# A change to a kernel

A Trainium2 kernel in raw Bass. Each change is traced through the code before it is run; then its result is given, and at the end why.

## The inputs

From the reference program:

~~~python
kernel_name = 'mk_xattn_ffn_d1_seqx_r2_1772a6'
~~~

The reference program's inputs, by name, type and shape:

~~~text
x: float32 [4, 2048, 512]
ctx_1024: float32 [4, 154, 512]
L0_xattn_Wq: float32 [1024, 512]
L0_xattn_Wk: float32 [512, 512]
L0_xattn_Wv: float32 [256, 512]
L0_xattn_Wo: float32 [512, 512]
L0_xattn_lam: float32 []
L0_xattn_g: float32 [512]
L0_ffn_ln1_g: float32 [512]
L0_ffn_ln1_b: float32 [512]
L0_ffn_w1: float32 [2048, 512]
L0_ffn_b1: float32 [2048]
L0_ffn_ln2_g: float32 [2048]
L0_ffn_ln2_b: float32 [2048]
L0_ffn_w2: float32 [512, 2048]
L0_ffn_b2: float32 [512]
~~~

## The kernel

This version passes the check below. Parts that the changes do not touch are left out, as marked.

~~~python
import math
from contextlib import ExitStack
import concourse.bass as bass
from concourse import mybir
F32 = mybir.dt.float32
F16 = mybir.dt.float16
ALU = mybir.AluOpType
ACT = mybir.ActivationFunctionType
AX = mybir.AxisListType
P = 128
D = 512
KD = D // P
BATCH, T, S = 4, 2048, 154
H, KV, DH = 16, 8, 32
HID = 2048
JH = HID // P
TB = 512
TT = TB // P
NBLK = BATCH * T // TB
BLK_PER_BATCH = T // TB
UNITS = 2 * H
KUNITS = 2 * KV
QM = UNITS * DH // P
UPT = P // DH
SR = S - P
SPAD = P + DH
STK = 3 * DH
STKM = STK + 2
# ... lines 29 to 32 left out
VSCALE = 16.0
OSCALE = PSCALE * VSCALE
EPS = 1e-5
LAMBDA_INIT = 0.8 - 0.6 * math.exp(-0.3 * 12)
UPB = 3
TBLK = -(-UNITS // UPB)
NT = TT * TBLK
ORDER = [m for p in range(QM // 2) for m in (p, p + QM // 2)]
ATTEND = [(w[0], int(w[1:] or 0)) for w in (
    "e2 g f2 y0 y1 s0 q0 z0 z1 y2 s1 v0 s2 h3 v1 s3 i3 v2 y3 s4 a0 v3 s5 q1 z2 v4 s6 a1 q2 v5 z3 s7 q3 v6 a2 v7 a3").split()]
QATT, QEARLY = 4, 7
FLAG = 3
NG = 3
XT_AT = {8: (0, 1), 10: (2, 3)}
# ... lines 47 to 56 stand in the diff
SIGNS_AHEAD = 3
# ... lines 58 to 64 stand in the diff
PAIR = 2 * UPT
QDMA = 3 * UPT * 16
def key_unit(slot):
    u = UPT * ORDER[slot // UPT] + slot % UPT
    return u // H * KV + (u % H) // (H // KV)
def maxima_beside(j):
    first = sum(MAXIMA_AT[:j])
    return list(range(first, first + MAXIMA_AT[j]))
def wait(eng, sem, c, per, k):
    if isinstance(c, int) and c * per + k <= 0:
        return
    eng.wait_ge(sem, c * per + k)
def build(nc, x, ctx, wq, wk, wv, wo, lam, g, ln1_g, ln1_b, w1, b1, ln2_g, ln2_b, w2, b2, out):
    x_blk = x.rearrange("b t d -> (b t) d").rearrange("(c s p) d -> c p s d", s=TT, p=P)
    out_blk = out.rearrange("b t d -> (b t) d").rearrange("(c s p) d -> c p s d", s=TT, p=P)
    k_store = nc.dram_tensor("k_store", (STKM, KUNITS, BATCH, SPAD), F16, kind="Internal").ap()
    v_store = nc.dram_tensor("v_store", (BATCH, P, KV * DH + QM // 2 * P), F32, kind="Internal").ap()
    VM = KV * DH
    with ExitStack() as es:
        def sb(name, shape, dt):
            return es.enter_context(nc.sbuf_tensor(name, shape, dt))
        def sem(name):
            return es.enter_context(nc.semaphore(name))
# ... lines 88 to 102 left out
        wqT_hi, wqT_lo = sb("wqT_hi", [P, KD, 2 * H * DH], F16), sb("wqT_lo", [P, KD, 2 * H * DH], F16)
        woT_hi, woT_lo = sb("woT_hi", [P, KD, D], F16), sb("woT_lo", [P, KD, D], F16)
        w1T, w2T = sb("w1T", [P, KD, HID], F16), sb("w2T", [P, JH, D], F16)
        ident, ident16, nident16 = sb("ident", [P, P], F32), sb("ident16", [P, P], F16), sb("nident16", [P, P], F16)
        ones, ones_rest = sb("ones", [P, P], F32), sb("ones_rest", [P, P], F16)
# ... lines 108 to 113 left out
        bias1, g2_col, b2ln_col, g_col, g1_col, b1ln_col = (
            vec_cols[:, at:at + n] for at, (_, n) in zip(vec_at, vec_src))
# ... lines 116 to 118 left out
        b1ln16 = sb("b1ln16", [P, KD, 2], F16)
        g2_row, out_const = sb("g2_row", [P, D], F32), sb("out_const", [P, D], F32)
        k_att = sb("k_att", [P, KUNITS, SPAD], F16)
        v_att = sb("v_att", [P, VM + QM // 2 * P], F32)
        stack_raw = sb("stack_raw", [P, UNITS * TB // 2], F32)
        stack = stack_raw[:].bitcast(F16).rearrange("p (u t) -> p u t", u=UNITS)
        ctxT = stack_raw[:, 0:KD * BATCH * S].rearrange("p (k b s) -> p k b s", k=KD, b=BATCH)
        o1 = KD * BATCH * S
# ... lines 127 to 129 left out
        NSTG = 5
        stage = stack_raw[:, o2:o2 + NSTG * D].rearrange("p (n d) -> p n d", n=NSTG)
        ARENA = 2 * 5 * TB + 3 * TT * D + JH * TB - TT * D
# ... lines 133 to 138 left out
        probs_raw = part(2 * 5 * TB)
        probs = probs_raw.rearrange("p (b n t) -> p b n t", b=2, n=5)
        x_in = probs_raw[:, 0:TT * D].rearrange("p (s d) -> p s d", s=TT)
        negmax = probs_raw[:, 6 * TB:6 * TB + TT * UNITS].rearrange("p (t u) -> p t u", t=TT)
        negmax16 = probs_raw[:, 6 * TB + TT * UNITS:6 * TB + TT * (UNITS + P // 2)].bitcast(F16).rearrange(
            "p (t e u) -> p t e u", t=TT, u=UNITS)
        xrows16 = part(KD * TB).bitcast(F16).rearrange("p (e k t) -> p e k t", e=2, k=KD)
        x_res_raw = part(TT * D)
        x_res = x_res_raw.rearrange("p (s d) -> p s d", s=TT)
        signs_late = x_res_raw.bitcast(F16).rearrange("p (n e t) -> p n e t", n=4, e=2)
        gg_raw = part(JH * TB)
        gg16 = gg_raw.bitcast(F16).rearrange("p (j e t) -> p j e t", j=JH, e=2)
        q32 = sb("q32", [P, 2, TB], F32)
        p16 = sb("p16", [P, 2, 2, TB], F16)
        p16_raw = p16[:].rearrange("p a b t -> p (a b t)").bitcast(F32)
        ln2_rows, pick = p16_raw[0:4, 2 * P:2 * P + D], p16_raw[0:4, 0:2 * P].rearrange("p (e n) -> p e n", e=2)
        rows16 = sb("rows16", [P, 2, KD, TB], F16)
        x_in0 = rows16[:].rearrange("p e k t -> p (e k t)").bitcast(F32).rearrange("p (s d) -> p s d", s=TT)
        attn16 = rows16
        q16 = sb("q16", [P, 2, 2, 2, TB], F16)
        q_pair = [q16[:, 0], q16[:, 1]]
        attn_raw = sb("attn_raw", [P, 9 * TB], F32)
        attn = attn_raw[:, 0:2 * TB].rearrange("p (b t) -> p b t", b=2)
        attn_sq = attn_raw[:, 2 * TB:4 * TB].rearrange("p (b t) -> p b t", b=2)
        o_first, l_first, cross_a, cross_b, l_prod = (attn_raw[:, n * TB:(n + 1) * TB] for n in range(4, 9))
        xhat = attn_raw[:, 0:TT * D].rearrange("p (s d) -> p s d", s=TT)
        gelu_t = attn_raw[:, 0:NG * TB].rearrange("p (b t) -> p b t", b=NG)
        gsq_t = attn_raw[:, NG * TB:2 * NG * TB].rearrange("p (b t) -> p b t", b=NG)
        acc = attn_raw[:, 2 * NG * TB:(2 * NG + 2) * TB].rearrange("p (e t) -> p e t", e=2)
        sq_acc = sb("sq_acc", [P, TB], F32)
        negmaxT = sq_acc[0:2 * UNITS, 0:TB // 2].bitcast(F16)
        signs = attn_raw[:, 0:8 * TB].bitcast(F16).rearrange("p (n e t) -> p n e t", n=8, e=2)
# ... lines 171 to 178 stand in the diff
        stats = sb("stats", [P, 2, TT, 6], F32)
        gate = sb("gate", [P, 1], F32)
        table = sb("table", [P, 2], F32)
        mv = sb("mv", [P, 2, TT, 2], F32)
        var = sb("var", [P, 4, TT], F32)
        rstd = sb("rstd", [P, 4, TT], F32)
        rms_scale = sb("rms_scale", [P, TT], F32)
        mean_g, meansq_g, var_g = sb("mean_g", [P, TT], F32), sb("meansq_g", [P, TT], F32), sb("var_g", [P, TT], F32)
        scale_g, shift_g = sb("scale_g", [P, TT], F32), sb("shift_g", [P, TT], F32)
        s_ident0, s_ident, s_consts = sem("ident_zero"), sem("ident_ready"), sem("consts_ready")
        s_vec, s_vect, s_vecc = sem("vectors_loaded"), sem("vectors_transposed"), sem("vectors_copied")
        s_w = [sem(f"ffn_weights_loaded{n}") for n in range(W_PIECES)]
        s_stage = [sem(f"stage_loaded{n}") for n in range(NSTG)]
        s_tile, s_tile_hi, s_tile_out = sem("tile_transposed"), sem("tile_hi"), sem("tile_out")
        s_gcol = sem("g_scaled")
        s_kv, s_k_hi, s_k_lo = sem("kv_product"), sem("k_hi"), sem("k_lo")
        s_kst, s_vst = sem("k_stored"), [sem("v_stored0"), sem("v_stored1")]
        s_krst, s_vnew = sem("key_rows_stored"), sem("v_new")
        s_krows, s_v0 = sem("key_rows"), sem("v_cleared")
        s_aabs = sem("abs_summed_by_scalar")
        s_abs, s_abssum, s_scale = sem("abs_summed"), sem("abs_total"), sem("scale_step")
        s_sign, s_ternT, s_ternC = sem("sign_ready"), sem("ternary_transposed"), sem("ternary_copied")
        s_b1ln, s_l2, s_pick, s_lnrow, s_lncopy, s_spread, s_bias, s_rows = (sem(n) for n in (
            "b1ln_split", "ln2_split", "pick_ready", "ln2_product", "ln2_copied", "ln2_spread", "bias_ready", "rows_ready"))
        s_xin, s_xres, s_katt, s_vatt = (sem(n) for n in (
            "x_in_loaded", "x_res_loaded", "k_att_loaded", "v_att_loaded"))
        s_st1, s_ag1, s_var1, s_rstd1, s_xhat1 = (sem(n) for n in (
            "ln1_stats", "ln1_aggr", "ln1_var", "ln1_rstd", "ln1_rows"))
        s_xt, s_xt_hi, s_xt_lo = sem("x_transposed"), sem("x_hi"), sem("x_lo")
        s_q, s_q_hi, s_q_lo = sem("q_product"), sem("q_hi"), sem("q_lo")
        s_pair_seen = sem("q_pair_seen")
        s_qst = [sem("even_pair_stacked"), sem("odd_pair_stacked")]
        s_t, s_tmax, s_nmhi, s_nmlo, s_nmt, s_nmc, s_nmst = (sem(n) for n in (
            "row_scores", "row_max", "negmax_hi", "negmax_lo", "negmax_transposed", "negmax_copied", "negmax_stacked"))
        s_s, s_p, s_r_hi, s_r_lo, s_pv, s_ol1, s_o2, s_ol2, s_inv, s_att = (sem(n) for n in (
            "scores", "probs", "rest_probs_hi", "rest_probs_lo", "values_done", "first_copied", "second_values_read", "second_read", "inverse_sum", "attn_ready"))
        s_q32, s_y, s_out, s_diff = sem("q_copied"), sem("ffn_out_read"), sem("out_ready"), sem("attn_unscaled")
        s_att_hi, s_att_lo, s_sq, s_sqsum = sem("attn_hi"), sem("attn_lo"), sem("attn_square"), sem("attn_square_sum")
        s_rms, s_var2, s_rstd2, s_rsc = sem("rms_sum"), sem("rms_var"), sem("rms_rstd"), sem("rms_scaled")
        s_wo, s_mid, s_st2, s_ag2, s_var3, s_rstd3, s_xhat2 = (sem(n) for n in (
            "out_projected", "mid_ready", "ln2_stats", "ln2_aggr", "ln2_var", "ln2_rstd", "ln2_rows"))
        s_ht, s_ht_hi, s_ht_lo = sem("h_transposed"), sem("h_hi"), sem("h_lo")
        s_f1, s_gelu, s_gsq, s_gg_hi, s_gg_lo, s_acc = (sem(n) for n in (
            "hidden", "gelu", "gelu_square", "gelu_hi", "gelu_lo", "gelu_summed"))
        s_f2, s_sums, s_gln, s_rstd4, s_const = (sem(n) for n in (
            "ffn_out", "gelu_sums", "gelu_ln_step", "gelu_rstd", "const_added"))
        s_stored = [sem(f"out_stored{tt}") for tt in range(TT)]
        s_gstep, s_gscaled = sem("gelu_ln_small_step"), sem("gelu_ln_scaled")
        tiles = [(ctx[b, r:r + n, :], n, "ctx", (b, r)) for b in range(BATCH) for r, n in ((0, P), (P, SR))]
        tiles += [(wk[r * P:(r + 1) * P, :], P, "wk", r) for r in range(D // P)]
        tiles += [(wv[r * P:(r + 1) * P, :], P, "wv", r) for r in range(VM // P)]
        tiles += [(wo[r * P:(r + 1) * P, :], P, "wo", r) for r in range(KD)]
        tiles += [(wq[r * P:(r + 1) * P, :], P, "wq", r) for r in range(QM)]
        N_KV_TILES = 2 * BATCH + D // P + VM // P
        KGRP = [(m, pair) for m in range(KUNITS * DH // P) for pair in range(BATCH // 2)]
        NTERN = 2 * JH
        NVEC = len(vec_src) + 2
        T_KEYS, T_VALUES = 2 * BATCH + D // P, N_KV_TILES + 2
        TERN_BANK = (0, 1, 2, 4)
        VEC_AT = N_KV_TILES - 3
        def keys_beside(n):
            return [g for g in range(len(KGRP)) if T_KEYS + g // 2 == n]
        def values_beside(n):
            return [b for b in range(BATCH) if T_VALUES + b == n]
# ... lines 243 to 250 left out
        def w1_region(r0, r1):
            if r1 <= 10:
                return arena[:, r0 * D:r1 * D]
            if r1 <= 14:
                return x_res_raw[:, (r0 - 10) * D:(r1 - 10) * D]
            return p16_raw[:, (r0 - 14) * D:(r1 - 14) * D]
        def weight_piece(g):
            n1 = len(W1_CUTS) - 1
            if g < n1:
                r0, r1 = W1_CUTS[g], W1_CUTS[g + 1]
                dst = w1_region(r0, r1)
                return dst, dst.rearrange("p (r d) -> p r d", d=D), w1.rearrange("(r p) d -> p r d", p=P)[:, r0:r1, :], (0, g)
            r = g - n1
            dst = gg_raw[:, r * HID:(r + 1) * HID]
            return dst, dst, w2.rearrange("(r p) h -> r p h", p=P)[r], (1, r)
        def natural(n):
            if n < JH:
                return w1_region(n, n + 1), 0
            q, r = divmod(n - JH, KD)
            return gg_raw[:, r * HID + q * D:r * HID + (q + 1) * D], 1
        def sign_pair(n):
            return signs[:, (n + 4) % 8] if n < JH else signs_late[:, n % 4]
# ... lines 273 to 284 stand in the diff
                        sp.wait_ge(s_tile, n - NSTG + 1)
                    sp.dma_start(stage[0:rows, n % NSTG, :], src).then_inc(s_stage[n % NSTG], 16)
                    if n == VEC_AT:
                        for at, (src, n_rows) in zip(vec_at, vec_src):
                            sp.dma_start(vec_rows[at:at + n_rows, :], src.rearrange("(k p) -> k p", p=P)).then_inc(s_vec, 16)
                        sp.dma_start(neglam[:], lam.rearrange("(a b) -> a b", a=1).broadcast_to([P, 1])).then_inc(s_vec, 16)
                        sp.dma_start(out_const[:], b2.rearrange("(a d) -> a d", a=1).broadcast_to([P, D])).then_inc(s_vec, 16)
                    if n == N_KV_TILES - 1:
                        load_x_in(0)
# ... lines 294 to 309 stand in the diff
                    sp.wait_ge(s_vst[half], 16 * BATCH // 2)
                load_keys(0)
                load_values(0)
            def load_keys(b):
                if b:
                    wait(sp, s_s, b * BLK_PER_BATCH, 2 * QM, 0)
                sp.dma_start(k_att[0:STKM], k_store[:, :, b, :]).then_inc(s_katt, 16)
            def load_values(b):
                if b:
                    wait(sp, s_pv, b * BLK_PER_BATCH, QM, 0)
                sp.dma_start(v_att[:], v_store[b]).then_inc(s_vatt, 16)
            def load_x_in(c):
                wait(sp, s_xt, c, TT, 0)
                if c >= 2:
                    wait(sp, s_pv, c - 1, QM, 0)
                sp.dma_start(x_in if c else x_in0, x_blk[c]).then_inc(s_xin, 16)
            def load_x_res(c, tt):
                if c:
                    wait(sp, s_stored[tt], c, 16, 0)
                sp.dma_start(x_res[:, tt, :], x_blk[c][:, tt, :]).then_inc(s_xres, 16)
            def stack_queries(c, p, before):
                wait(sp, s_q_lo, c, QM, 2 * p + 2)
                if before is not None:
                    sp.sem_inc(s_pair_seen, 1)
                    wait(sp, s_s, before, 2 * QM, 4 * p + 4)
                for i in range(UPT):
                    slots = stack[:, PAIR * p:PAIR * (p + 1), :].rearrange("p (n i) t -> p n i t", n=2)
                    for c3, e in enumerate((0, 1, 0)):
                        sp.dma_start(slots[DH * c3:DH * c3 + DH, :, i, :],
                                     q_pair[p % 2][DH * i:DH * i + DH, :, e, :]).then_inc(s_qst[p % 2], 16)
            def stack_maxima(c):
                wait(sp, s_nmc, c, 1, 1)
                for e in range(2):
                    sp.dma_start(stack[STK + e:STK + e + 1, :, :],
                                 negmaxT[UNITS * e:UNITS * (e + 1), :]).then_inc(s_nmst, 16)
            def store(c, tt):
                wait(sp, s_out, c, TT, tt + 1)
                sp.dma_start(out_blk[c][:, tt, :], x_res[:, tt, :]).then_inc(s_stored[tt], 16)
            def iteration(i):
# ... lines 349 to 354 left out
                if i == 0:
                    for p in range(QATT // 2):
                        stack_queries(1, p, 0)
                    sp.wait_ge(s_ternT, NTERN)
# ... lines 359 to 371 left out
            for p in range(QM // 2):
                if p == 2:
                    sp.wait_ge(s_sign, 4)
# ... lines 375 to 381 left out
            for tt in range(TT):
                sp.wait_ge(s_stored[tt], NBLK * 16)
        @block.gpsimd
        def _(pool):
# ... lines 386 to 399 left out
            def q_lo(c, n):
                wait(pool, s_q_hi, c, QM, n + 1)
                pair = q_pair[n // 2 % 2]
                pool.tensor_tensor(pair[:, n % 2, 1, :], q32[:, n % 2, :], pair[:, n % 2, 0, :],
# ... lines 404 to 452 left out
                        q_lo(i + 1, n)
                for j in range(JH):
                    if j:
                        sum_gelu(i, j)
            setup()
            power(0, s_var1, s_rstd1, 0)
            for what, n in POOL_PROLOGUE:
                if what == "s":
                    power(0, s_var1, s_rstd1, n)
                elif what == "q":
                    q_lo(0, n)
            for i in range(NBLK):
                iteration(i)
            add_constant(NBLK - 1, range(TT))
# ... lines 467 to 472 stand in the diff
                    act.wait_ge(s_tile, n + 1)
                    bank = ps[:, n % 4, :].rearrange("p (k r) -> p k r", k=KD)
                    if kind == "ctx":
                        b, r = at
                        act.copy(ctxT[:, :, b, r:r + rows], bank[:, :, 0:rows]).then_inc(s_tile_hi, 1)
                    elif kind in ("wk", "wv"):
                        dst = wkT if kind == "wk" else wvT
                        act.copy(dst[:, :, at * P:(at + 1) * P], bank).then_inc(s_tile_hi, 1)
                    elif kind == "wq":
                        act.mul(wqT_hi[:, :, at * P:(at + 1) * P], bank, WSCALE).then_inc(s_tile_hi, 1)
                    else:
                        act.wait_ge(s_gcol, 1)
                        for k in range(KD):
                            ins = act.activation(woT_hi[:, k, at * P:(at + 1) * P], bank[:, k, :], ACT.Identity,
                                                 scale=g_col[:, k:k + 1])
                        ins.then_inc(s_tile_hi, 1)
                    for g in keys_beside(n):
                        m, pair = KGRP[g]
                        act.wait_ge(s_kv, g + 1)
                        if g == 0:
# ... lines 493 to 498 stand in the diff
                g = SUMS_BY_ACT[n]
                src, _, _, (w, col) = weight_piece(g)
                words = W1_CUTS[g + 1] * D - W1_CUTS[g] * D if w == 0 else HID
                act.wait_ge(s_w[g], 16)
                done = sum(at < n for at in SUMS_BY_ACT)
# ... lines 504 to 512 stand in the diff
                    wait(act, s_xt, c, TT, tt + 1)
                    act.copy(xrows16[:, 0, :, tt * P:(tt + 1) * P],
                             ps[:, x_bank(c, tt), :].rearrange("p (k t) -> p k t", k=KD)).then_inc(s_xt_hi, 1)
# ... lines 516 to 521 stand in the diff
                    wait(act, s_qst[p % 2], c, QDMA * QM // 4, QDMA * (p // 2))
                act.mul(q32[:, n % 2, :], ps[:, query_bank(c, n), :], 1.0 / WSCALE).then_inc(s_q32, 1)
                wait(act, s_q32, c, QM, n + 1)
                act.copy(q_pair[p % 2][:, n % 2, 0, :], q32[:, n % 2, :]).then_inc(s_q_hi, 1)
            def copy_first(c, gi):
                if gi % 2:
                    return
                wait(act, s_pv, c, QM, gi + 1)
                wait(act, s_ol2, c, KD, gi // 2)
                if gi == 0:
                    wait(act, s_sums, c, 1, 0)
                act.copy(o_first, ps[:, B_O, :])
                act.copy(l_first, ps[:, B_L, :]).then_inc(s_ol1, 1)
            def exponentials(c, gi):
                buf = gi % 2
# ... lines 537 to 573 left out
            def ternary_copy(n):
                act.wait_ge(s_ternT, n + 1)
                dst, src = ternary_out(n)
                act.copy(dst, src).then_inc(s_ternC, 1)
# ... lines 578 to 592 left out
                if ahead:
                    for n in range(QATT, QEARLY):
                        q_hi(i + 1, n)
                load_table(ACT.Gelu)
                h_hi(i)
                if ahead:
                    for n in range(QEARLY, QM):
                        q_hi(i + 1, n)
                for j in range(JH):
                    gelu(i, j)
                    if ahead2 and j in XT_AT:
                        x_hi(i + 2, XT_AT[j])
                load_table(ACT.Exp)
            setup()
# ... lines 607 to 614 stand in the diff
                    q_hi(0, n)
            for i in range(NBLK):
                iteration(i)
        @block.vector
        def _(dve):
            def vector_columns():
                dve.wait_ge(s_vec, 16 * NVEC)
                dve.wait_ge(s_vect, 1)
                dve.tensor_copy(vec_cols[:], ps[:, 7, 0:NV]).then_inc(s_vecc, 1)
                dve.wait_ge(s_vecc, 1)
                dve.tensor_scalar(g_col, g_col, WSCALE, None, ALU.mult)
                dve.tensor_scalar(neglam[:], neglam[:], -1.0, None, ALU.mult).then_inc(s_gcol, 1)
            def setup():
                dve.memset(ones[:], 1.0)
                dve.memset(ones_rest[:], 0.0)
                dve.memset(krows, MSCALE)
# ... lines 631 to 636 stand in the diff
                    dve.memset(ones_rest[DH * i:DH * i + SR, DH * i:DH * i + DH], 1.0 / PSCALE)
                dve.memset(krows[:, :, S:SPAD], 0.0).then_inc(s_krows, 2)
                dve.wait_ge(s_ident, 2)
                dve.tensor_scalar(nident16[:], ident[:], -1.0, None, ALU.mult)
                dve.tensor_copy(ident16[:], ident[:]).then_inc(s_consts, 1)
                for n, (_, rows, kind, at) in enumerate(tiles):
                    bank = ps[:, n % 4, :].rearrange("p (k r) -> p k r", k=KD)
                    if n == N_KV_TILES - 1:
                        vector_columns()
                    if kind == "wq":
                        dve.wait_ge(s_tile_hi, n + 1)
                        cols = slice(at * P, (at + 1) * P)
                        dve.scalar_tensor_tensor(wqT_lo[:, :, cols], bank, WSCALE, wqT_hi[:, :, cols],
                                                 ALU.mult, ALU.subtract).then_inc(s_tile_out, 1)
                    elif kind == "wo":
                        dve.wait_ge(s_tile_hi, n + 1)
                        cols = slice(at * P, (at + 1) * P)
                        for k in range(KD):
                            ins = dve.scalar_tensor_tensor(woT_lo[:, k, cols], bank[:, k, :], g_col[:, k:k + 1],
                                                           woT_hi[:, k, cols], ALU.mult, ALU.subtract)
                        ins.then_inc(s_tile_out, 1)
                    for g in keys_beside(n):
                        m, pair = KGRP[g]
                        dve.wait_ge(s_k_hi, g + 1)
                        src = ps[:, 4 + g % 2, 0:2 * S].rearrange("p (b s) -> p b s", b=2)
                        dve.tensor_tensor(k16[:, m, 1, 2 * pair:2 * pair + 2, 0:S], src,
                                          k16[:, m, 0, 2 * pair:2 * pair + 2, 0:S], ALU.subtract).then_inc(s_k_lo, 1)
                    if n in SUMS_BY_DVE:
                        weight_sum(n)
                    if n == N_KV_TILES + 2:
                        ln1_stats(0)
                    if n == N_KV_TILES + 3:
# ... lines 669 to 678 stand in the diff
                            if e:
                                dve.wait_ge(s_vnew, 9 * b + 5)
                            for i in range(UPT):
                                rows = slice(DH * i, DH * i + SR)
                                src = bank[rows, VM:2 * VM].rearrange("p (m e d) -> p m e d", e=2, d=DH)[:, :, i // 2, :]
                                hi, lo = (v_new[b][rows, VM:].bitcast(F16).rearrange(
                                    "p (h m e d) -> p h m e d", h=2, e=UPT, d=DH)[:, h, :, i, :] for h in range(2))
                                if e == 0:
                                    dve.tensor_scalar(hi, src, VSCALE, None, ALU.mult).then_inc(s_vnew, 1)
                                else:
                                    dve.scalar_tensor_tensor(lo, src, VSCALE, hi, ALU.mult, ALU.subtract).then_inc(s_vnew, 1)
            def weight_sum(n):
                g = SUMS_BY_DVE[n]
                src, _, _, (w, col) = weight_piece(g)
# ... lines 693 to 700 stand in the diff
                ins.then_inc(s_l2, 1)
                dve.wait_ge(s_b1ln, 1)
                dve.tensor_tensor(b1ln16[:, :, 1], b1ln_col, b1ln16[:, :, 0], ALU.subtract).then_inc(s_b1ln, 1)
                dve.wait_ge(s_l2, 1)
                for e, col in ((0, g2_col), (1, b2ln_col)):
                    ins = dve.tensor_tensor(ln2_16[:, e, 1, :], col[:], ln2_16[:, e, 0, :], ALU.subtract)
                ins.then_inc(s_l2, 1)
                dve.wait_ge(s_abssum, 1)
                dve.tensor_reduce(wtotal[:], ps[:, 4, 0:2 * (len(W1_CUTS) - 1)].rearrange("p (w c) -> p w c", w=2), AX.X,
                                  ALU.add).then_inc(s_scale, 1)
                dve.wait_ge(s_scale, 1)
                dve.tensor_scalar(wmean[:], wtotal[:], 1.0 / (HID * D), EPS, ALU.mult, ALU.max).then_inc(s_scale, 1)
                dve.wait_ge(s_scale, 2)
                dve.reciprocal(wscale[:], wmean[:]).then_inc(s_scale, 1)
                dve.wait_ge(s_scale, 3)
                dve.reciprocal(wstep[:], wscale[:]).then_inc(s_scale, 1)
                dve.wait_ge(s_kst, 16 * 3 * KUNITS // UPT)
# ... lines 718 to 726 stand in the diff
                    dve.wait_ge(s_ternT, n - 3)
                dve.tensor_scalar(pair[:, 0, :], src, wscale[:, w:w + 1], 0.5, ALU.mult, ALU.is_gt)
                dve.tensor_scalar(pair[:, 1, :], src, wscale[:, w:w + 1], -0.5, ALU.mult, ALU.is_lt).then_inc(s_sign, 1)
            def bias_vector():
                dve.wait_ge(s_bias, 1)
                dve.tensor_copy(bias_sums[:, 0, :], ps[:, 3, 0:2 * JH]).then_inc(s_bias, 1)
                parts = bias_sums[:, 0, :].rearrange("p (j e) -> p j e", e=2)
                dve.wait_ge(s_bias, 2)
                dve.tensor_tensor(bias_sums[:, 1, 0:JH], parts[:, :, 0], parts[:, :, 1], ALU.add).then_inc(s_bias, 1)
                dve.wait_ge(s_bias, 3)
                dve.scalar_tensor_tensor(bias1, bias_sums[:, 1, 0:JH], wstep[:, 0:1], bias1, ALU.mult,
                                         ALU.add).then_inc(s_bias, 1)
            def output_vectors(j):
                if j == VECTORS_AT[0]:
# ... lines 741 to 771 left out
            def x_lo(c, tts=range(TT)):
                for tt in tts:
                    wait(dve, s_xt_hi, c, TT, tt + 1)
                    cols = slice(tt * P, (tt + 1) * P)
                    dve.tensor_tensor(xrows16[:, 1, :, cols], ps[:, x_bank(c, tt), :].rearrange("p (k t) -> p k t", k=KD),
                                      xrows16[:, 0, :, cols], ALU.subtract).then_inc(s_xt_lo, 1)
# ... lines 778 to 792 left out
            def copy_maxima(c):
                wait(dve, s_nmt, c, 1, 1)
                wait(dve, s_nmst, c, 32, 0)
                dve.tensor_copy(negmaxT, ps[0:2 * UNITS, B_O, 0:TB // 2].bitcast(F16)).then_inc(s_nmc, 1)
# ... lines 797 to 822 left out
            def mid_rows(c):
# ... lines 824 to 830 left out
                def mid(half):
                    for tt in (2 * half, 2 * half + 1):
# ... lines 833 to 835 left out
                def variances(half):
                    tts = slice(2 * half, 2 * half + 2)
                    for tt in (2 * half, 2 * half + 1):
                        wait(dve, s_mid, c, TT, tt + 1)
                        dve.bn_stats(stats[:, 1, tt, :], x_res[:, tt, :]).then_inc(s_st2, 1)
                    wait(dve, s_st2, c, TT, 2 * half + 2)
                    dve.memset(gate[:], 0.0)
                    for tt in (2 * half, 2 * half + 1):
                        ins = dve.bn_aggr(mv[:, 1, tt, :], stats[:, 1, tt, :])
                    ins.then_inc(s_ag2, 1)
                    wait(dve, s_ag2, c, 2, half + 1)
# ... lines 847 to 936 left out
            for what, n in DVE_PROLOGUE:
# ... lines 938 to 963 left out
        def _(pe):
            def setup():
                pe.wait_ge(s_ident, 2)
                for n, (_, rows, kind, at) in enumerate(tiles):
                    pe.wait_ge(s_stage[n % NSTG], 16 * (n // NSTG + 1))
                    if n >= 4:
                        pe.wait_ge(s_tile_hi, n - 3)
                        lo_read = sum(t[2] in ("wq", "wo") for t in tiles[:n - 3])
                        if lo_read:
                            pe.wait_ge(s_tile_out, lo_read)
                    for k in range(KD):
                        ins = pe.transpose(ps[:, n % 4, k * P:k * P + rows], stage[0:rows, n % NSTG, k * P:(k + 1) * P],
                                           ident[0:rows, 0:rows])
                    ins.then_inc(s_tile, 1)
                    if n == N_KV_TILES - 1:
                        pe.wait_ge(s_vec, 16 * NVEC)
                        pe.transpose(ps[:, 7, 0:NV], vec_rows, ident[0:NV, 0:NV]).then_inc(s_vect, 1)
                    for g in keys_beside(n):
                        m, pair = KGRP[g]
                        if g == 0:
                            pe.wait_ge(s_tile_hi, T_KEYS)
                        if g >= 2:
                            pe.wait_ge(s_k_lo, g - 1)
# ... lines 987 to 990 left out
                    for b in values_beside(n):
                        if b == 0:
                            pe.wait_ge(s_tile_hi, N_KV_TILES)
                            pe.wait_ge(s_vecc, 1)
                        if b >= 2:
                            pe.wait_ge(s_vnew, 9 * (b - 1))
# ... lines 997 to 999 left out
                        for k in range(KD):
                            for i in range(UPT):
                                ins = pe.matmul(bank[DH * i:DH * i + SR, VM:2 * VM], ctxT[:, k, b, P:S], wvT[:, k, :],
# ... lines 1003 to 1005 left out
                pe.wait_ge(s_vnew, 9 * BATCH)
                pe.wait_ge(s_tile_hi, len(tiles))
                pe.wait_ge(s_tile_out, sum(t[2] in ("wq", "wo") for t in tiles))
                pe.wait_ge(s_k_lo, len(KGRP))
            def weight_totals():
                pe.wait_ge(s_abs, len(SUMS_BY_DVE))
                pe.wait_ge(s_aabs, len(SUMS_BY_ACT))
                pe.matmul(ps[:, 4, 0:2 * (len(W1_CUTS) - 1)], ones[:], wabs[:].rearrange("p w c -> p (w c)"), start=True,
                          stop=True).then_inc(s_abssum, 1)
            def ternary(n):
                pe.wait_ge(s_sign, n + 1)
                if n >= JH:
                    pe.wait_ge(s_ternC, n)
                elif n >= 4:
                    pe.wait_ge(s_ternC, n - 3)
                else:
                    pe.wait_ge(s_xt_lo, min(n + 1, TT - 1))
                pair, bank = sign_pair(n), ternary_bank(n)
                for k in range(KD):
                    cols = slice(k * P, (k + 1) * P)
                    pe.matmul(ps[:, bank, cols], pair[:, 0, cols], ident16[:], start=True, stop=False)
                    ins = pe.matmul(ps[:, bank, cols], pair[:, 1, cols], nident16[:], start=False, stop=True)
                ins.then_inc(s_ternT, 1)
            def bias_vector():
                pe.wait_ge(s_ternC, JH)
                wait(pe, s_q32, 0, QM, QM)
                pe.wait_ge(s_b1ln, 2)
                for j in range(JH):
                    for k in range(KD):
                        ins = pe.matmul(ps[:, 3, 2 * j:2 * j + 2], w1T[:, k, j * P:(j + 1) * P], b1ln16[:, k, :],
                                        start=(k == 0), stop=(k == KD - 1))
                ins.then_inc(s_bias, 1)
            def output_vectors(j):
                if j == VECTORS_AT[1]:
                    pe.wait_ge(s_ternC, NTERN)
                    pe.wait_ge(s_l2, 2)
                    wait(pe, s_q32, 1, QM, QM)
                    for n in range(JH):
                        ins = pe.matmul(ps[0:4, 1, :], ln2_16[:, :, :, n].rearrange("p e h -> p (e h)"), w2T[:, n, :],
                                        start=(n == 0), stop=(n == JH - 1))
                    ins.then_inc(s_lnrow, 1)
                elif j == VECTORS_AT[3]:
                    pe.wait_ge(s_lncopy, 1)
# ... lines 1049 to 1052 left out
            def split_product(dst, w_hi, w_lo, r_hi, r_lo, first, last):
                pe.matmul(dst, w_hi, r_hi, start=first, stop=False)
                pe.matmul(dst, w_hi, r_lo, start=False, stop=False)
                return pe.matmul(dst, w_lo, r_hi, start=False, stop=last)
            def x_transposes(c, tts=range(TT)):
                for tt in tts:
                    if c < 2:
                        wait(pe, s_xt_lo, c, TT, 0)
                    elif tt < 2:
                        wait(pe, s_q32, c - 1, QM, QM)
                    else:
                        wait(pe, s_xt_lo, c, TT, tt - 1)
# ... lines 1065 to 1071 left out
            def queries(c, n):
                m = ORDER[n]
                wait(pe, s_xt_lo, c, TT, TT)
                if c == 0:
                    if n >= 2:
                        wait(pe, s_q32, c, QM, n - 1)
# ... lines 1078 to 1080 left out
                elif 2 <= n < 4:
                    wait(pe, s_q32, c, QM, n)
# ... lines 1083 to 1086 left out
                elif n == 7:
                    wait(pe, s_q32, c, QM, 6)
# ... lines 1089 to 1093 left out
            def row_scores(c, tb):
# ... lines 1095 to 1103 left out
                for w, u in enumerate(range(u0, u1)):
                    ins = pe.matmul(ps[:, row_bank(c, tb), w * S:(w + 1) * S], stack[0:STK, u, tt * P:(tt + 1) * P],
                                    k_att[0:STK, key_unit(u), 0:S], start=True, stop=True)
                ins.then_inc(s_t, 1)
            def transpose_maxima(c):
                wait(pe, s_nmlo, c, 1, 1)
                for tt in range(TT):
                    ins = pe.transpose(ps[:, B_O, 0:TB // 2].bitcast(F16)[:, tt * P:(tt + 1) * P],
                                       negmax16[:, tt, :, :].rearrange("p e u -> p (e u)"), ident16[:])
                ins.then_inc(s_nmt, 1)
            def scores(c, gi):
                if gi == 0:
# ... lines 1116 to 1119 left out
                    if c < NBLK - 1:
                        wait(pe, s_xt_lo, c + 1, TT, TT)
                else:
                    wait(pe, s_p, c, 2 * QM, 2 * gi)
                for i in range(UPT):
                    u = UPT * gi + i
                    ins = pe.matmul(ps[:, i, :], k_att[0:STKM, key_unit(u), 0:P], stack[0:STKM, u, :], start=True, stop=True)
                    if i == 1:
                        ins.then_inc(s_s, 1)
                for i in range(UPT):
                    u = UPT * gi + i
                    ins = pe.matmul(ps[DH * i:DH * i + DH, B_SREST, :], k_att[0:STKM, key_unit(u), P:SPAD],
                                    stack[0:STKM, u, :], start=True, stop=True)
                ins.then_inc(s_s, 1)
            def values(c, gi):
# ... lines 1135 to 1143 left out
                for i in range(UPT):
                    kv = (UPT * m + i) // (H // KV)
                    pe.matmul(ps[DH * i:DH * i + DH, b_o, :], v_att[:, kv * DH:(kv + 1) * DH], probs[:, buf, i, :],
# ... lines 1147 to 1149 left out
                if gi == 0 and c < NBLK - 1:
                    wait(pe, s_q32, c + 1, QM, 1)
                for i in range(UPT):
                    pe.matmul(ps[DH * i:DH * i + DH, b_l, :], ones[:, 0:DH], probs[:, buf, i, :], start=True, stop=False)
                wait(pe, s_r_lo, c, QM, gi + 1)
                v_hi, v_lo = (v_att[:, VM:].bitcast(F16).rearrange("p (h n) -> p h n", h=2)[:, h, m * P:(m + 1) * P]
# ... lines 1156 to 1173 left out
            def h_transposes(c):
                if c == 0:
                    pe.wait_ge(s_ternC, NTERN)
                if c < NBLK - 1:
                    wait(pe, s_q32, c + 1, QM, 5)
# ... lines 1179 to 1206 left out
            def ffn_step(c, j, banks):
                wait(pe, s_gg_lo, c, JH, j + 1)
                for tt, bank in enumerate(banks):
# ... lines 1210 to 1222 left out
            def iteration(i):
                ahead, ahead2 = i < NBLK - 1, i < NBLK - 2
                tiles_done = queries_done = 0
                for what, n in ATTEND if i else FIRST:
                    if what == "s":
                        scores(i, n)
                    elif what == "w":
                        if queries_done > 1:
                            wait(pe, s_q32, 1, QM, queries_done)
# ... lines 1232 to 1246 left out
                    elif what == "q" and ahead:
                        if i == 0 and n:
                            pe.wait_ge(s_ternC, JH + tiles_done)
# ... lines 1250 to 1272 left out
                        output_vectors(j)
                    for tb in beside[:2]:
                        row_scores(i + 1, tb)
                    if j >= FLAG:
                        ffn_step(i, j - FLAG, banks)
                    for tb in beside[2:]:
                        row_scores(i + 1, tb)
                    if ahead2 and j in XT_AT:
                        x_transposes(i + 2, XT_AT[j])
                for j in range(JH - FLAG, JH):
                    ffn_step(i, j, banks)
            setup()
            for what, n in PE_PROLOGUE:
                if what == "t":
# ... lines 1287 to 1293 stand in the diff
                elif what == "a":
                    weight_totals()
                elif what == "b":
                    bias_vector()
                elif what == "m":
                    for tt in range(TT):
                        row_scores(0, n * TT + tt)
                elif what == "n":
                    transpose_maxima(0)
            for i in range(NBLK):
                iteration(i)
            gelu_sums(NBLK - 1)
    return nc
_INS = ["x", "ctx_1024", "L0_xattn_Wq", "L0_xattn_Wk", "L0_xattn_Wv", "L0_xattn_Wo", "L0_xattn_lam", "L0_xattn_g",
        "L0_ffn_ln1_g", "L0_ffn_ln1_b", "L0_ffn_w1", "L0_ffn_b1", "L0_ffn_ln2_g", "L0_ffn_ln2_b", "L0_ffn_w2",
        "L0_ffn_b2"]
def kernel(**inputs):
# ... lines 1311 to 1321 left out
    out = nc.dram_tensor("out", (BATCH, T, D), F32, kind="ExternalOutput").ap()
    build(nc, *args, out)
    return run_bass_kernel_spmd(nc, [arrays], core_ids=[0]).results[0]["out"]
~~~

## The check

Each version is built for the chip and then run in the instruction-level simulator with its race detector on. The run must end, and the outputs must be finite and agree with the reference within bounds. A version can fail by a data race, a semaphore race, a deadlock, NaN or inf, wrong values, a read of memory that it has not written, or a refusal by the build. The simulator fills memory that was never written with NaN and refuses most reads of bytes that still belong to an earlier tile.

## Change 1, to the kernel above

~~~diff
--- before.py
+++ after.py
@@ -47,10 +47,10 @@
 def tokens(text):
     return [(w[0], int(w[1:])) for w in text.split()]
 PE_PROLOGUE = tokens("x0 q0 q1 a0 q2 t0 t1 t2 q3 t3 t4 t5 q4 t6 t7 m0 q5 t8 t9 m1 q6 t10 m2 t11 q7 m3 t12 m4 t13 m5 t14 "
-                     "m6 t15 m7 m8 m9 m10 b0 x1 n0")
-DVE_PROLOGUE = tokens("x0 a0 t0 t1 t2 t3 t4 t5 t6 t7 t8 m0 t9 t10 m1 t11 m2 t12 m3 t13 m4 t14 s1 m5 t15 r1 m6 m7 m8 m9 m10 "
-                      "n0 b0 x1 n1")
-ACT_PROLOGUE = tokens("x0 q0 q1 a0 q2 t0 t1 t2 q3 t3 t4 t5 q4 t6 t7 q5 t8 t9 q6 t10 t11 q7 t12 t13 t14 t15 x1")
+                     "m6 t15 m7 x1 m8 m9 m10 b0 n0")
+DVE_PROLOGUE = tokens("x0 a0 t0 t1 t2 t3 t4 t5 t6 t7 t8 m0 t9 t10 m1 t11 m2 t12 m3 t13 m4 t14 s1 m5 t15 r1 m6 m7 m8 x1 m9 m10 "
+                      "n0 b0 n1")
+ACT_PROLOGUE = tokens("x0 q0 q1 q2 t0 t1 t2 q3 t3 t4 t5 q4 t6 t7 q5 t8 t9 q6 t10 t11 q7 t12 t13 t14 t15 x1")
 POOL_PROLOGUE = tokens("q0 q1 q2 q3 q4 q5 q6 s1 q7")
 FIRST = tokens("q0 w0 s0 w1 s1 w2 v0 w3 s2 w4 v1 w5 s3 w6 v2 w7 s4 w8 a0 v3 w9 s5 w10 v4 q1 s6 a1 v5 q2 s7 q3 w11 v6 w12 a2 w13 "
                "v7 w14 a3 w15")
@@ -58,7 +58,7 @@
 W1_CUTS, W2_PIECES = (0, 4, 8, 10, 14, 16), 4
 W_PIECES = len(W1_CUTS) - 1 + W2_PIECES
 LOADS_AT = {14: (0,), 15: (1,), 16: (2, 3), 17: (4, 5), 18: (6,), 19: (7,), 20: (8,)}
-SUMS_BY_ACT, SUMS_BY_DVE = {17: 0, 19: 2, 20: 4, 22: 5, JH * 2: 7}, {18: 1, 20: 3, JH * 2: 6, JH * 2 + 1: 8}
+SUMS_BY_ACT, SUMS_BY_DVE = {17: 0, 19: 2, 20: 4, 22: 5, 24: 7}, {18: 1, 20: 3, 23: 6, 25: 8}
 VECTORS_AT = (1, 2, 3, 5, 6)
 MAXIMA_AT = (1, 2, 2) + (3,) * (JH - 3)
 TLAST = JH - 1
@@ -171,8 +171,10 @@
         k16 = attn_raw[:, 0:KV * BATCH * SPAD // 2].bitcast(F16).rearrange(
             "p (m e b s) -> p m e b s", m=KUNITS // UPT, e=2, b=BATCH)
         vec_rows = sq_acc[0:NV, 0:P]
-        v_new = [attn_raw[:, at:at + 3 * TB // 2] for at in (6 * TB, 15 * TB // 2, 0, 3 * TB // 2)]
-        v_first, v_second = attn_raw[:, 6 * TB:], attn_raw[:, 0:3 * TB]
+        v_first = attn_raw[:, 6 * TB:]
+        v_new = [v_first[:, 0:3 * TB // 2], v_first[:, 3 * TB // 2:],
+                 q32[:].rearrange("p b t -> p (b t)")[:, 0:3 * TB // 2],
+                 q16[:, 1].rearrange("p a b t -> p (a b t)").bitcast(F32)[:, 0:3 * TB // 2]]
         bias_sums = attn_raw[:, 8 * TB:8 * TB + 4 * JH].rearrange("p (e j) -> p e j", e=2)
         krows = k_att[0:2]
         ln2_16 = sb("ln2_16", [P, 2, 2, JH], F16)
@@ -273,12 +275,6 @@
         block = es.enter_context(nc.Block())
         @block.sync
         def _(sp):
-            def store_keys(m):
-                sp.wait_ge(s_k_lo, 2 * m + 2)
-                for c3, e in enumerate((0, 0, 1)):
-                    dst = k_store[DH * c3:DH * c3 + DH, UPT * m:UPT * m + UPT, :, :]
-                    sp.dma_start(dst.rearrange("d u b s -> u d (b s)"), k16[:, m, e, :, :].rearrange(
-                        "p b s -> p (b s)")).then_inc(s_kst, 16)
             def setup():
                 for n, (src, rows, _, _) in enumerate(tiles):
                     if n >= NSTG:
@@ -294,16 +290,6 @@
                     for piece in LOADS_AT.get(n, ()):
                         _, dst, src, _ = weight_piece(piece)
                         sp.dma_start(dst, src).then_inc(s_w[piece], 16)
-                    if n == N_KV_TILES:
-                        sp.wait_ge(s_krows, 2)
-                        for b in range(BATCH):
-                            sp.dma_start(k_store[STK:STKM, :, b, :], krows).then_inc(s_krst, 16)
-                    if 0 <= n - T_KEYS - NSTG < KUNITS // UPT:
-                        store_keys(n - T_KEYS - NSTG)
-                    b = n - T_VALUES - NSTG
-                    if 0 <= b < BATCH:
-                        sp.wait_ge(s_vnew, 9 * b + 9)
-                        sp.dma_start(v_store[b], v_new[b]).then_inc(s_vst[b % 2], 16)
                 sp.wait_ge(s_krst, 16 * BATCH)
                 sp.wait_ge(s_kst, 16 * 3 * KUNITS // UPT)
                 for half in range(2):
@@ -467,6 +453,15 @@
             power(3, s_gln, s_rstd4, NBLK - 1)
         @block.scalar
         def _(act):
+            def store_keys(m):
+                act.wait_ge(s_k_lo, 2 * m + 2)
+                for c3, e in enumerate((0, 0, 1)):
+                    dst = k_store[DH * c3:DH * c3 + DH, UPT * m:UPT * m + UPT, :, :]
+                    act.dma_start(dst.rearrange("d u b s -> u d (b s)"), k16[:, m, e, :, :].rearrange(
+                        "p b s -> p (b s)")).then_inc(s_kst, 16)
+            def store_values(b):
+                act.wait_ge(s_vnew, 9 * b + 9)
+                act.dma_start(v_store[b], v_new[b]).then_inc(s_vst[b % 2], 16)
             def setup():
                 act.wait_ge(s_consts, 1)
                 for n, (_, rows, kind, at) in enumerate(tiles):
@@ -493,6 +488,14 @@
                             act.wait_ge(s_v0, 1)
                         src = ps[:, 4 + g % 2, 0:2 * S].rearrange("p (b s) -> p b s", b=2)
                         act.copy(k16[:, m, 0, 2 * pair:2 * pair + 2, 0:S], src).then_inc(s_k_hi, 1)
+                    if n == T_KEYS:
+                        act.wait_ge(s_krows, 2)
+                        for b in range(BATCH):
+                            act.dma_start(k_store[STK:STKM, :, b, :], krows).then_inc(s_krst, 16)
+                    if 0 <= n - T_KEYS - 1 < KUNITS // UPT:
+                        store_keys(n - T_KEYS - 1)
+                    if 0 <= n - T_VALUES - 2 < BATCH:
+                        store_values(n - T_VALUES - 2)
                     if n in SUMS_BY_ACT:
                         weight_sum(n)
             def weight_sum(n):
@@ -504,9 +507,6 @@
                 if done:
                     act.wait_ge(s_aabs, done)
                 abs_out = q16[:, 0].rearrange("p a b t -> p (a b t)")[:, 0:words]
-                if n not in range(len(tiles)):
-                    act.wait_ge(s_kst, 16 * 3 * KUNITS // UPT)
-                    abs_out = attn_raw[:, 4 * TB:6 * TB].bitcast(F16)
                 act.activation(abs_out, src, ACT.Abs, accum_out=wabs[:, w, col:col + 1]).then_inc(s_aabs, 1)
             def x_hi(c, tts=range(TT)):
                 for tt in tts:
@@ -516,6 +516,8 @@
             def q_hi(c, n):
                 p = n // 2
                 wait(act, s_q, c, QM, n + 1)
+                if c == 0 and n in (0, 2):
+                    act.wait_ge(s_vst[n // 2], 16 * BATCH // 2)
                 if n >= 2:
                     wait(act, s_q_lo, c, QM, n - 1)
                 if n % 2 == 0:
@@ -607,8 +609,6 @@
             for what, n in ACT_PROLOGUE:
                 if what == "t":
                     ternary_copy(n)
-                elif what == "a":
-                    weight_sum(JH * 2)
                 elif what == "x":
                     x_hi(n)
                 elif what == "q":
@@ -631,6 +631,8 @@
                 dve.memset(k16.rearrange("p m e b s -> p (m e b) s")[:, :, S:SPAD], 0.0)
                 dve.memset(table[:], 0.0)
                 dve.memset(wabs[:], 0.0)
+                dve.memset(v_new[2], 0.0)
+                dve.memset(v_new[3], 0.0)
                 dve.memset(v_first, 0.0).then_inc(s_v0, 1)
                 dve.wait_ge(s_v0, 1)
                 for i in range(UPT):
@@ -669,10 +671,6 @@
                         ln1_rows(0)
                     for b in values_beside(n):
                         dve.wait_ge(s_kv, len(KGRP) + b + 1)
-                        if b == 2:
-                            dve.wait_ge(s_kst, 16 * 3 * KUNITS // UPT)
-                            dve.memset(v_second, 0.0).then_inc(s_v0, 1)
-                            dve.wait_ge(s_v0, 2)
                         bank = ps[:, 6 + b % 2, :]
                         dve.tensor_scalar(v_new[b][:, 0:VM], bank[:, 0:VM], OSCALE, None, ALU.mult).then_inc(s_vnew, 1)
                         for e in range(2):
@@ -693,8 +691,6 @@
                 dve.wait_ge(s_w[g], 16)
                 dve.tensor_reduce(wabs[:, w, col:col + 1], src, AX.X, ALU.add, apply_absolute_value=True).then_inc(s_abs, 1)
             def weight_scales():
-                for n in (JH * 2, JH * 2 + 1):
-                    weight_sum(n)
                 dve.tensor_copy(b1ln16[:, :, 0], b1ln_col).then_inc(s_b1ln, 1)
                 for e, col in ((0, g2_col), (1, b2ln_col)):
                     ins = dve.tensor_copy(ln2_16[:, e, 0, :], col[:])
@@ -718,9 +714,9 @@
             def ternary(n):
                 src, w = natural(n)
                 pair = sign_pair(n)
-                if n in (2, 4):
+                if n == 2:
                     for half in range(2):
-                        dve.wait_ge(s_vst[half], 16 * (n // 2))
+                        dve.wait_ge(s_vst[half], 16)
                 if 8 <= n < JH:
                     dve.wait_ge(s_ternT, n - 7)
                 elif n >= JH + 4:
@@ -1287,7 +1283,8 @@
                     ternary(n)
                 elif what == "x":
                     if n:
-                        pe.wait_ge(s_bias, 2)
+                        pe.wait_ge(s_ternC, JH)
+                        wait(pe, s_q32, 0, QM, QM)
                     x_transposes(n)
                 elif what == "q":
                     queries(0, n)
~~~

### Trace

1. Hunks in order.
 - Prologue tokens: x1 moves ahead of m8 on PE and ahead of m9 on DVE; ACT loses a0.
 - SUMS_BY_ACT and SUMS_BY_DVE: pieces 6, 7, 8 are summed at tiles 23, 24, 25.
 - v_new[2] and v_new[3] move from attn_raw to q32 and q16[:, 1]; v_second goes.
 - SP's krows, key and value stores (s_krst, s_kst, s_vst) move to the scalar queue at other tiles.
 - weight_sum loses its attn_raw scratch and its s_kst wait.
 - q_hi gains s_vst waits at n = 0 and 2.
 - DVE setup clears v_new[2] and v_new[3]; the s_kst wait and v_second memset at b == 2 go.
 - weight_scales loses two sums; ternary keeps an s_vst wait only at n == 2.
 - PE x1 waits on s_ternC and s_q32 instead of s_bias.

2. Tile counts: 8 ctx + 4 wk + 2 wv + 4 wo + 8 wq = 26, so n runs 0 to 25. N_KV_TILES = 14, T_KEYS = 12, T_VALUES = 16. The new sum keys 23, 24, 25 are inside the loop. Piece 6 loads at n = 18, 7 at 19, 8 at 20, all earlier. `weight_totals` waits for 4 on s_abs and 5 on s_aabs, and the loops give 4 and 5.

3. Scratch: abs_out is q16[:, 0], 2048 fp16, and piece 7 has HID = 2048 words, so it fits. Could the abs at n = 24 still be writing when q_hi(0, 0) writes q16[:, 0]? The ACT mul at n = 25 comes later on a strict FIFO queue and raises s_tile_hi to 26. PE setup waits `s_tile_hi, len(tiles)` before queries, and q_hi waits s_q. Closed.

4. New v_new views: 256 + 512 = 768 words each. q32 flattened has 1024. q16[:, 1] has 2048 fp16 = 1024 fp32, at offset 2048 in a row of 4096 fp16, so the bitcast is aligned and legal in form. The partial row blocks (26 of each 32) leave gaps; `dve.memset(v_new[2], 0.0)` and the v_new[3] one fill them before the DMA reads whole rows. v_new[0] and v_new[1] keep words 6TB to 7.5TB and 7.5TB to 9TB. The scratch q16[:, 0] and v_new[3] in q16[:, 1] do not meet.

5. Key stores on ACT: `0 <= n - T_KEYS - 1 < 4` gives n = 13 to 16. At n = 13 store_keys(0) waits s_k_lo >= 2, which DVE raises at n = 12 after ACT's k_hi 0 and 1. At n = 16 store_keys(3) waits 8, raised by DVE at n = 15 after k_hi 6 and 7 at ACT n = 15. Every needed ACT step is earlier, so no cycle. The krows stores wait s_krows, and SP waits s_krst before load_keys overwrites k_att.

6. Value stores on ACT: n = 18 to 21. At n = 18 the wait is s_vnew >= 9, from DVE n = 16, which needs s_tile_hi 17 (ACT n = 16) and PE's values(0). At n = 20 the wait is 27, from DVE n = 18, which needs s_tile_hi 19, raised at ACT n = 18, and s_w[1], loaded at SP n = 15. PE's values(2) needs s_vnew 9. At n = 21 the wait is 36, from DVE n = 19, needing s_tile_hi 20 from ACT n = 19. No cycle. ACT may issue plain DMAs: the Trainium skill's DMA page lists it as an HWDGE issuer.

7. Overwriting v_new[2] and v_new[3]: q_hi(0, 0) writes q32 words 0 to 511 and q_hi(0, 1) words 512 to 1023. The wait is s_vst[0] >= 32, meaning stores 0 and 2 complete. q_hi(0, 2) writes q16[:, 1] after s_vst[1] >= 32, stores 1 and 3. Pool's q_lo follows s_q_hi. Closed.

8. attn_raw reuse by signs: ternary(0) writes 4TB to 5TB, (1) 5TB, (2) 6TB, (3) 7TB, (4) 0. k16 covers 0 to 5TB; weight_scales waits for all of s_kst (192) first. ternary(2) and (3) overlap v_new[0] and v_new[1], hence the wait of 16 on each s_vst. Could store 2 supply part of that 16? The Trainium skill warns that DMAs sharing a semaphore can mix counts. Both increments come from one issuing queue, spaced two tiles, and the earlier version had the same pair on SP under the same wait of 16, with no completion wait between them. The skill does not order their completions, so a small risk stays, one the change does not enlarge. The dropped wait at n = 4 guarded a region that no longer holds values.

9. x1 on PE: after m7, it waits s_ternC 16 and s_q32 8, then s_xt_lo 4. x_bank is left out. ternary n < 4 into banks 0, 1, 2, 4 waits s_xt_lo 1, 2, 3, 3, which suggests x banks 0 to 3, with bank 3 a query bank (the bias matmul there waits s_q32). Those two waits then cover all four banks. Row scores coexist with ternary and queries, so they should lie elsewhere. xrows16 is free because q32 8 implies all block-0 queries finished.

10. Can b0, now after x1, write bank 3 before x_lo(1) has read it? bias_vector waits no s_xt_lo. PE runs m9 and m10 between, and reusing a row bank must wait for DVE maxima; DVE does x1 before m9. With few row banks, m10's tiles need maxima from m9 or later, which follow x_lo(1), itself after x_hi(1). The wait line is left out, but the order closes on that basis.

11. Can scores(0, 0) write bank 3 before DVE copies the bias? s_xt_lo 8 no longer implies that. The maxima rows of stack come through n1: DVE order is n0, b0, n1, so s_nmc follows the bias copy, then stack_maxima raises s_nmst. scores reads those rows; its waits are left out, but the data need that wait. Closed on that basis.

12. Deadlock over x1: PE needs t15 copied and q7 copied, both earlier on ACT. DVE m8 needs PE m8, after x1's transposes, which need x0's s_xt_lo 4 and r1's rows, both issued before m6. PE n0 needs DVE n0, which does not depend on PE n0; DVE b0 needs PE b0, before PE n0. No cycle.

13. Forecast: the riskiest new access is q_hi writing q32 over v_new[2], closed by `act.wait_ge(s_vst[n // 2], 16 * BATCH // 2)`. The next is bank 3 between x1, b0 and scores, closed through the DVE order. No certain fault follows; a pass is expected, with the remaining risk in hidden bank maps.

Verdict before the run: it passes the check (chance of passing: 80 in 100).

### Result

The version failed with a semaphore race.

~~~text
SemaphoreRace: DVE (I-7461) waits for semaphore $128 v_stored0 >= 16, which can be met by Activation (I-3175) (incremented it to 16) and also by Activation (I-3186) (incremented it to 32): on hardware the wait may pass after either.
~~~

## Trying a fix

Step 8 names this fault: DVE's wait on v_stored0 >= 16 at ternary(2) can be met by either Activation store, I-3175 or I-3186, since stores 0 and 2 share that semaphore. The repair here pairs stores 0 and 1, waited for in full, and stores 2 and 3 for q_hi.

~~~diff
--- before.py
+++ after.py
@@ -462,5 +462,5 @@
             def store_values(b):
                 act.wait_ge(s_vnew, 9 * b + 9)
-                act.dma_start(v_store[b], v_new[b]).then_inc(s_vst[b % 2], 16)
+                act.dma_start(v_store[b], v_new[b]).then_inc(s_vst[b // 2], 16)
             def setup():
                 act.wait_ge(s_consts, 1)
@@ -517,6 +517,6 @@
                 p = n // 2
                 wait(act, s_q, c, QM, n + 1)
-                if c == 0 and n in (0, 2):
-                    act.wait_ge(s_vst[n // 2], 16 * BATCH // 2)
+                if c == 0 and n == 0:
+                    act.wait_ge(s_vst[1], 16 * BATCH // 2)
                 if n >= 2:
                     wait(act, s_q_lo, c, QM, n - 1)
@@ -716,6 +716,5 @@
                 pair = sign_pair(n)
                 if n == 2:
-                    for half in range(2):
-                        dve.wait_ge(s_vst[half], 16)
+                    dve.wait_ge(s_vst[0], 16 * BATCH // 2)
                 if 8 <= n < JH:
                     dve.wait_ge(s_ternT, n - 7)
~~~

Each s_vst semaphore now ends at 32 and every printed wait asks for 32, so no further increment can stand in. ternary(2) waits for v_new[0] and v_new[1], q_hi(0, 0) for v_new[2] and v_new[3], and SP still waits for both. All stores precede q_hi on Activation, so no cycle arises. A second fault hidden by the first, likely around the bank 3 order of x1 and b0, is the main risk. Chance of passing: 80 in 100.

The patched version passed the check.

The run confirms that the regrouped semaphores remove the reported race and that nothing else fails the check; the patched version was not run on a chip. The patch cures the fault, since `ternary(2)` now waits for the whole count of stores 0 and 1. `q_hi(0, 0)` now also waits for store 3, whose source it does not write.

## Why change 1 failed

For a wait for at least a count, an uncounted increment that could stand in for a counted one is safe only when it is ordered after the wait or after the counted increments, or when the counted increments were already ordered before the wait. This is settled from the tools' source. Here store 2 is issued on Activation at tile 20 without any printed wait for store 0 and before the wait in `ternary(2)`, so its increment is ordered after neither.

Likely protection before: SP issued tile 25's load after all four stores, and `weight_scales` on DVE waited on it through PE's `s_stage` and `s_abssum`.

On a chip, the Trainium skill's DMA page says two in-flight DMAs can fill one count with mixed engine completions. The signs could then overwrite `v_new[0]` while store 0 still reads it (not run).

The trace in hindsight. Step 8 went wrong. It asked "Could store 2 supply part of that 16?", cited the right warning, then let it go because the earlier version had the pair "on SP under the same wait of 16" and the risk was "one the change does not enlarge". That equality was assumed. The printed code shows a difference: on SP the tile 25 load followed the stores, and its `s_stage` wait reached DVE through PE and `s_abssum`. The move to ACT drops that tail.

Step 13 then called q_hi's write over `v_new[2]` the riskiest new access, although its wait for the full 32 has no such ambiguity, and it placed the remaining risk in hidden bank maps, although the wait of 16 from step 8 was still open.

Step 10 closed bank 3 from unseen row-bank waits. The patched version leaves `bias_vector` as it was and passes, so the check found no race there. The counts in steps 2, 5 and 6 hold on recount.

To carry over. When DMAs that share a semaphore move to another issuing queue, check every wait below the final count, and look for a later awaited DMA on the old queue that had ordered all their increments before that wait.
